# A change to a kernel

A Trainium2 kernel in raw Bass. Each change is traced through the code before it is run; then its result is given, and at the end why.

## The inputs

The reference program's inputs, by name, type and shape:

~~~text
x: float32 [6250, 128]
src: int32 [200000]
dst: int32 [200000]
L0_gnn_w: float32 [256, 128]
L0_gnn_a: float32 [128, 1]
L1_gnn_W: float32 [128, 128]
L1_gnn_A_left: float32 [4, 32, 1]
L1_gnn_A_right: float32 [4, 32, 1]
L1_gnn_residual_projection: float32 [128, 128]
~~~

## The kernel

This version passes the check below. Parts that the changes do not touch are left out, as marked.

~~~python
from contextlib import ExitStack
import concourse.bass as bass
from concourse import mybir
F32 = mybir.dt.float32
BF16 = mybir.dt.bfloat16
I32 = mybir.dt.int32
U32 = mybir.dt.uint32
ALU = mybir.AluOpType
ACT = mybir.ActivationFunctionType
AX = mybir.AxisListType
RMAX = bass.bass_isa.ReduceOp.max
P = 128
C = 128
# ... lines 14 to 55 left out
NBK = 49
PAIRS = 25
SCORE_COLS = 32
GX = 7
# ... lines 60 to 78 left out
def bin_windows(nc, k, PQ, rows, wide_rows, src_rows, X, x, src, dst, e0):
    NB, RING, E = NBK, 3, dst.shape[0]
    LANE_G, BLK_G, SUB_B, SUB_T, SPREADS = 8, 7, 7, 6, 4
    HALF, LATE = W_T // 2, 8
    EARLY = W_T - LATE
    SAME, FIRST, SECOND = 37 * W_T, FIRST_WINDOWS, 4
    F32R = mybir.dt.float32r
    with Stage(nc) as ctx:
        def sb(name, shape, dt=F32):
            return ctx.enter_context(nc.sbuf_tensor(f"bin_{name}", shape, dt))
# ... lines 89 to 124 left out
        with nc.Block() as block:
# ... lines 126 to 151 left out
            def _(dve):
# ... lines 153 to 166 left out
                def find(n):
                    if n >= RING:
                        dve.wait_ge(s["base"], n - RING + 1)
                        dve.wait_ge(s["payload"], n - RING + 1)
# ... lines 171 to 193 left out
                def sum_rank(n):
# ... lines 195 to 198 left out
                    nc.vector.tensor_reduce(rank_sum[:, n % 2, :], rank_ps, AX.X, ALU.add).then_inc(s["rank_summed"], 1)
# ... lines 200 to 237 left out
            def _(pe):
# ... lines 239 to 245 left out
                def rank(n):
# ... lines 247 to 258 left out
                    halves = eq.rearrange("p (h x) -> p h x", h=2)
# ... lines 260 to 295 left out
                def project(n):
                    pe.wait_ge(s["x_in_sbuf"], n + 1)
                    if n >= 2:
                        pe.wait_ge(s["low"], n - 1)
                    nc.tensor.matmul(prod[:, n % 2, 0:2 * C], xt[:, n % 2, :], k.w0, start=True, stop=False, skip_group_check=True
                                     ).then_inc(s["product"], 1)
                def take_off(n):
                    if n == 0:
                        pe.wait_ge(s["const"], 1)
                    pe.wait_ge(s["high"], n + 1)
# ... lines 306 to 322 left out
            def _(act):
                def spread_key(n):
# ... lines 325 to 335 left out
                    nc.scalar.copy(key_b, k.key[:, n, :].unsqueeze(2).to_broadcast([P, W_T, HALF])).then_inc(s["key_spread"], 1)
                def take_base(n):
# ... lines 338 to 340 left out
                    nc.scalar.copy(base_sum[:], base_ps).then_inc(s["base_summed"], 1)
# ... lines 342 to 348 left out
                def place_late(n):
# ... lines 350 to 352 left out
                    nc.scalar.activation(lanes[:, EARLY:W_T], far[:], ACT.Relu, scale=-1.0, bias=k.one_col[:]).then_inc(s["late_lanes"], 1)
# ... lines 354 to 359 left out
                def take_raw(n):
# ... lines 361 to 366 left out
                    nc.scalar.copy(raw[:, n % 2, :], slots_ps).then_inc(s["raw"], 1)
                def take_bytes(n):
# ... lines 369 to 372 left out
                    nc.scalar.copy(as_bytes[0:2 * NB, n % 2, :], turned).then_inc(s["bytes"], 1)
                def take_x(n):
# ... lines 375 to 377 left out
                    nc.scalar.copy(xt[:, n % 2, :], xps).then_inc(s["x_in_sbuf"], 1)
                def take_high(n):
                    act.wait_ge(s["product"], n + 1)
                    nc.scalar.copy(PQ[:, n, 0, :], prod[:, n % 2, 0:2 * C]).then_inc(s["high"], 1)
                def take_low(n):
                    act.wait_ge(s["rest"], n + 1)
                    nc.scalar.copy(PQ[:, n, 1, :], prod[:, n % 2, 0:2 * C]).then_inc(s["low"], 1)
# ... lines 385 to 409 left out
def score_edges(nc, k, PQ, rows, e0, den_out, flag, edges):
    NB, PER = NBK, 13
    R = PAIRS * PER
    HOTS, EARLY, RING, LANES = 3, 3, 4, 3
# ... lines 414 to 421 left out
    with Stage(nc) as ctx:
        def sb(name, shape, dt=F32):
            return ctx.enter_context(nc.sbuf_tensor(f"sc_{name}", shape, dt))
# ... lines 425 to 434 left out
        hot = sb("onehot", [P, HOTS, 4, 2, 2, P], F32R)
# ... lines 436 to 438 left out
        lane_pairs = sb("lane_pairs", [P, 2, 2, NB, 2], BF16)
# ... lines 440 to 444 left out
        halves = (slice(0, PAIRS), slice(PAIRS, NB))
# ... lines 446 to 486 left out
        with nc.Block() as block:
            @block.sync
            def _(sp):
                for pair in range(PAIRS):
# ... lines 491 to 493 left out
                    for j in range(2 if pair == 0 else 0, 6):
                        if pair >= 1 or j >= 2:
                            used = last_group_step(pair, j - 2) if j >= 2 else last_group_step(pair - 1, j + 4)
                            sp.wait_ge(s["hot"], used + 1)
                            sp.wait_ge(s["away"], late_steps(used + 1))
                        load_score_rows(sp, k, rows, pair, j, 8, got[:, j % 2], loaded[j % 2])
                    if pair >= 1:
                        sp.wait_ge(s["hot"], last_group_step(pair - 1, 6) + 1)
                    load_score_rows(sp, k, rows, pair, 6, 1, last_got[:], last_loaded)
            @block.vector
            def _(dve):
                ch = Chain(dve, s["chain"])
                def make(r):
# ... lines 507 to 511 left out
                    nc.vector.tensor_scalar(hot[:, r % HOTS, 0:early, :, 0:nw, :], bytes_of(r)[:, 0:early, :, 0:nw, :],
                                            k.part1[:, 0:1], None, ALU.is_equal).then_inc(s["hot"], 1)
# ... lines 514 to 520 left out
                def take_rest(pair):
                    n0, nw = 2 * pair, (2 if pair < PAIRS - 1 else 1)
                    dve.wait_ge(s["part_high"], pair + 1)
                    if pair >= 1:
                        dve.wait_ge(s["part_middle"], pair)
                        dve.wait_ge(s["parts"], pair)
                    nc.vector.tensor_tensor(rest[:, 0:nw], e0[:, n0:n0 + nw, 0:NB], ep[:, pair % 2, 0:nw, :, 0], ALU.subtract
                                            ).then_inc(s["part_rest"], 1)
                def take_low(pair):
                    nw = 2 if pair < PAIRS - 1 else 1
                    dve.wait_ge(s["part_middle"], pair + 1)
                    nc.vector.tensor_tensor(ep[:, pair % 2, 0:nw, :, 2], rest[:, 0:nw], ep[:, pair % 2, 0:nw, :, 1], ALU.subtract
                                            ).then_inc(s["parts"], 1)
                def lane_hot(pair, i):
                    c = pair * DEN + i
                    o, b0 = den_items(pair)[i]
                    if c >= LANES:
                        dve.wait_ge(s["added"], c - LANES + 1)
                    if i == 0:
                        dve.wait_ge(s["staged"], pair + 1)
                    compare_lanes(nc, k, ohs[:, c % LANES], lane_pairs[:, pair % 2, o, b0:b0 + GX, :]).then_inc(s["lane_hot"], 1)
# ... lines 542 to 559 left out
                for r in range(LAST):
# ... lines 561 to 575 left out
                    for pair in due("low", r):
                        take_low(pair)
# ... lines 578 to 581 left out
                nc.vector.tensor_reduce(den_out[:, 0:NB], nps[:, 0:3 * NB].rearrange("p (i q) -> p i q", q=3), AX.X, ALU.add)
            @block.tensor
            def _(pe):
                def gather(r):
                    pair, step, b0, w, nw = of(r)
                    pe.wait_ge(s["hot"], r + 1)
# ... lines 588 to 590 left out
                    for u in range(0, w, 2):
# ... lines 592 to 594 left out
                        for b in range(u, u + v):
                            for q in range(2):
                                nc.tensor.matmul(z[:, b, 0:nw, :], PQ[:, b0 + b, q, 0:C], hot[:, r % HOTS, b, 0, 0:nw, :],
                                                 start=(b == u and q == 0), stop=False)
                        for n in range(nw):
                            for q in range(2):
                                ins = nc.tensor.matmul(z[:, u:u + v, n, :], PQ[:, 2 * pair + n, q, C:2 * C], hot[:, r % HOTS, u:u + v, 1, n, :],
                                                       start=False, stop=(n == nw - 1 and q == 1))
                    ins.then_inc(s["z"], 1)
                def dot(pair, j):
# ... lines 605 to 607 left out
                    for q in range(4 if j < 6 else 1):
                        zu = zl[:, (steps_of(pair) + 2 * j + q // 2) % RING, q % 2 * 512:(q % 2 + 1) * 512].rearrange("p (b n l) -> p b n l", n=2, l=P)
# ... lines 610 to 621 left out
                def add(pair, i):
# ... lines 623 to 627 left out
                    for b in range(GX):
                        at = 3 * (b0 + b)
                        ins = nc.tensor.matmul(nps[:, at:at + 3], ohs[:, c % LANES, b, :], ep[:, pair % 2, o, b0 + b, :],
                                               start=False, stop=False, skip_group_check=True)
                    ins.then_inc(s["added"], 1)
                pe.wait_ge(s["const"], 1)
                for r in range(LAST + 1):
# ... lines 635 to 643 left out
                    pair, step = divmod(r - 2, PER)
# ... lines 645 to 652 left out
            def _(act):
                def make(r):
# ... lines 655 to 664 left out
                    nc.scalar.activation(hot[:, r % HOTS, EARLY, :, 0:nw, :], away[:, :, 0:nw, :], ACT.Relu,
                                         bias=k.one_col[:, 0:1], scale=-1.0).then_inc(s["late_hot"], 1)
                def positive(r):
                    pair, step, b0, w, nw = of(r)
                    act.wait_ge(s["z"], r + 1)
                    if r >= RING:
                        of_pair, of_step = divmod(r - RING, PER)
                        act.wait_ge(s["dotted"], group_of(of_pair, of_step // 2) + 1)
                    z = zps[:, r % 2].rearrange("p (b n l) -> p b n l", n=2, l=P)[:, 0:w, 0:nw, :]
                    y = zl[:, r % RING].rearrange("p (b n l) -> p b n l", n=2, l=P)[:, 0:w, 0:nw, :]
                    nc.scalar.activation(y, z, ACT.Relu, scale=1.0 - ALPHA).then_inc(s["positive"], 1)
                def keep(pair):
# ... lines 677 to 679 left out
                    nc.scalar.copy(dots[:], dps[:, pair % 2, :]).then_inc(s["kept"], 1)
                def exponent(pair):
                    act.wait_ge(s["turned"], pair + 1)
                    for o in range(2 if pair < PAIRS - 1 else 1):
                        t = tps[:].rearrange("p (u o) r -> p u o r", o=2)
                        for u in range(2):
                            nc.scalar.activation(
                                e0[:, 2 * pair + o, u:48:2].rearrange("p (j q) -> p j q", q=4),
                                t[:, u, o, :].rearrange("p (q j) -> p j q", j=SCORE_COLS)[:, 0:6, :], ACT.Exp)
                        ins = nc.scalar.activation(e0[:, 2 * pair + o, 48:49], t[:, 0, o, 6:7], ACT.Exp)
                    ins.then_inc(s["exp"], 1)
                def take_high(pair):
                    n0, nw = 2 * pair, (2 if pair < PAIRS - 1 else 1)
                    act.wait_ge(s["exp"], pair + 1)
                    if pair >= 2:
                        act.wait_ge(s["added"], (pair - 1) * DEN)
                    nc.scalar.copy(ep[:, pair % 2, 0:nw, :, 0], e0[:, n0:n0 + nw, 0:NB]).then_inc(s["part_high"], 1)
                def take_middle(pair):
                    nw = 2 if pair < PAIRS - 1 else 1
                    act.wait_ge(s["part_rest"], pair + 1)
                    nc.scalar.copy(ep[:, pair % 2, 0:nw, :, 1], rest[:, 0:nw]).then_inc(s["part_middle"], 1)
                def stage(pair):
# ... lines 702 to 704 left out
                    nc.scalar.copy(lane_pairs[:, pair % 2, 0:nw], k.SL[:, 0, 2 * pair:2 * pair + nw, 0:NB].unsqueeze(3)
                                   .to_broadcast([P, nw, NB, 2])).then_inc(s["staged"], 1)
                act.wait_ge(s["const"], 1)
                make(0)
                for r in range(LAST):
                    if r + 1 < R and of(r + 1)[3] > EARLY:
                        make(r + 1)
                    if 1 <= r <= R:
                        positive(r - 1)
                    for pair in due("keep", r):
                        keep(pair)
                    for pair in due("exponent", r):
                        exponent(pair)
                    for pair in due("stage", r):
                        stage(pair)
                    for pair in due("high", r):
                        take_high(pair)
                    for pair in due("middle", r):
                        take_middle(pair)
def compare_lanes(nc, k, out, lanes):
    pairs = [P, GX, P // 2, 2]
    return nc.vector.tensor_tensor(out.rearrange("p i (u v) -> p i u v", v=2),
                                   k.iota_b[:].rearrange("p (u v) -> p u v", v=2).unsqueeze(1).to_broadcast(pairs),
                                   lanes.unsqueeze(2).to_broadcast(pairs), ALU.is_equal)
# ... lines 729 to 735 stand in the diff
        def sb(name, shape, dt=F32):
            return ctx.enter_context(nc.sbuf_tensor(f"l0_{name}", shape, dt))
        def ps(name, shape, dt=F32):
# ... lines 739 to 752 stand in the diff
        def chunk(c):
            return slice(c * GX, (c + 1) * GX)
        def wait_scaled(eng, c):
            late = len([i for i in BY_SCALAR if i <= c])
            if c in BY_SCALAR:
                eng.wait_ge(s["scaled_late"], late)
            else:
                eng.wait_ge(s["scaled"], c + 1 - late)
        with nc.Block() as block:
            @block.sync
            def _(sp):
                for u in range(R):
                    n, g = divmod(u, PER)
                    if u >= LOADS:
                        sp.wait_ge(s["hot"], u - LOADS + 1)
                    sp.dma_start(got[:, u % LOADS], src_rows[n, g * GX:(g + 1) * GX].rearrange("b l -> (b l)").partition_broadcast(P)
                                 ).then_inc(loaded[u % LOADS], 16)
            @block.vector
            def _(dve):
                ch = Chain(dve, s["chain"])
                def scale(c):
                    nc.vector.tensor_tensor(xs[:, chunk(c), :], X[:, chunk(c), :],
                                            rden[:, chunk(c)].unsqueeze(2).to_broadcast([P, GX, C]), ALU.mult).then_inc(s["scaled"], 1)
                def part_rest(c):
                    wait_scaled(dve, c)
                    dve.wait_ge(s["part_high"], c + 1)
                    nc.vector.tensor_tensor(xs[:, chunk(c), :], xs[:, chunk(c), :], parts[:, chunk(c), 0, :], ALU.subtract
                                            ).then_inc(s["part_rest"], 1)
                def part_low(c):
                    dve.wait_ge(s["part_middle"], c + 1)
                    nc.vector.tensor_tensor(parts[:, chunk(c), 2, :], xs[:, chunk(c), :], parts[:, chunk(c), 1, :], ALU.subtract
                                            ).then_inc(s["part_low"], 1)
                def make(u):
                    dve.wait_ge(loaded[u % LOADS], 16 * (u // LOADS + 1))
                    if u >= RING:
                        dve.wait_ge(s["gathered"], u - RING + 1)
                    nc.vector.tensor_scalar(hot[:, u % RING].rearrange("p i l -> p (i l)"), got[:, u % LOADS], k.part1[:, 0:1],
                                            None, ALU.is_equal).then_inc(s["hot"], 1)
                def weigh(t):
                    n, g = divmod(t, PER)
# ... lines 793 to 805 stand in the diff
                def average(n):
                    dve.wait_ge(s["stats"], n + 1)
# ... lines 808 to 824 stand in the diff
                    if c < PER:
                        part_rest(c)
                    if c - 1 < PER:
# ... lines 828 to 859 stand in the diff
                    n, g = divmod(t, PER)
                    pe.wait_ge(s["hot"], t + 1)
                    if n == 0:
# ... lines 863 to 868 stand in the diff
                                                   parts[:, g * GX + i, q, :], start=(q == 0), stop=(q == 2))
# ... lines 870 to 883 stand in the diff
                        gather(t + 2)
                    if t >= 0:
                        add_up(t)
            @block.scalar
            def _(act):
                def scale(c):
                    for b in range(c * GX, (c + 1) * GX):
                        ins = nc.scalar.activation(xs[:, b, :], X[:, b, :], ACT.Copy, scale=rden[:, b:b + 1])
                    ins.then_inc(s["scaled_late"], 1)
                def part_high(c):
                    wait_scaled(act, c)
                    nc.scalar.copy(parts[:, chunk(c), 0, :], xs[:, chunk(c), :]).then_inc(s["part_high"], 1)
# ... lines 896 to 911 stand in the diff
                    nc.scalar.copy(lane_pairs[:, n % 2], k.SL[:, 1, n, 0:NB].unsqueeze(2).to_broadcast([P, NB, 2])
                                   ).then_inc(s["staged"], 1)
                stage(0)
                act.wait_ge(s["chain"], 2)
                part_high(0)
                scale(2)
                part_high(1)
                part_middle(0)
                part_high(2)
                part_middle(1)
                part_high(3)
                part_middle(2)
                for t in range(R):
                    c = t + 4
                    if c < PER:
                        if c in BY_SCALAR:
                            scale(c)
# ... lines 929 to 936 stand in the diff
    return S[:, 10:45, :].rearrange("p b c -> p (b c)").bitcast(BF16).rearrange("p (u a x) -> p u a x", u=AHEAD_1, a=2)
def place_of_rows(k, got, S, u):
    if u < LOADS_1:
        return got[:, u], k.rows_loaded[u], 16
    if u < LOADS_1 + AHEAD_1:
        return rows_ahead(S)[:, u - LOADS_1], k.rows_ahead[u - LOADS_1], 16
    turn, slot = divmod(u - LOADS_1 - AHEAD_1, LOADS_1)
    return got[:, slot], k.rows_loaded[slot], 16 * (turn + 2)
def load_rows(sp, k, got, S, wide_rows, u):
    b, g = divmod(u, NBK // GX)
    to, arrives, _ = place_of_rows(k, got, S, u)
    sp.dma_start(to.rearrange("p a x -> p (a x)"),
                 wide_rows[g, 2 * b:2 * b + 2].rearrange("a i l -> (a i l)").partition_broadcast(P)).then_inc(arrives, 16)
def norm_and_project(nc, k, X, mean_var, hp, R, got, S, wide_rows):
    NB, PER = NBK, 3
    HW, W = C + 2 * HEADS, 2 * C + 2 * HEADS
    G = -(-NB // PER)
    with Stage(nc) as ctx:
        def sb(name, shape, dt=F32):
            return ctx.enter_context(nc.sbuf_tensor(f"np_{name}", shape, dt))
        def ps(name, shape):
            return ctx.enter_context(nc.psum_tensor(f"np_{name}", shape, F32))
        s = {n: ctx.semaphore("np_" + n) for n in (
            "chain", "deviation", "normed", "turned", "turned_in_sbuf", "product", "high", "kept", "rest", "middle", "low")}
# ... lines 961 to 969 left out
        with nc.Block() as block:
# ... lines 971 to 975 left out
            def _(dve):
                ch = Chain(dve, s["chain"])
                def norm(g):
                    for b in range(g * PER, g * PER + count(g)):
                        ins = nc.vector.tensor_scalar(X[:, b, :], X[:, b, :], mean_var[:, b, 0:1], rstd[:, b:b + 1], ALU.subtract, ALU.mult)
                    ins.then_inc(s["normed"], 1)
                def take_rest(g):
                    dve.wait_ge(s["high"], g + 1)
                    if g >= 2:
                        dve.wait_ge(s["low"], g - 1)
                    nc.vector.tensor_tensor(rest[:, g % 2, 0:count(g), :], product(g), hp[:, blocks(g), 0, :], ALU.subtract
                                            ).then_inc(s["rest"], 1)
                def take_low(g):
                    dve.wait_ge(s["middle"], g + 1)
                    nc.vector.tensor_tensor(hp[:, blocks(g), 2, :], rest[:, g % 2, 0:count(g), :], hp[:, blocks(g), 1, :],
                                            ALU.subtract).then_inc(s["low"], 1)
# ... lines 992 to 997 left out
                for g in range(G + 1):
                    if g + 2 < G:
                        norm(g + 2)
                    if g < G:
                        take_rest(g)
                    if g >= 1:
                        take_low(g - 1)
# ... lines 1005 to 1029 left out
            def _(act):
                def take_turned(g):
# ... lines 1032 to 1034 left out
                    nc.scalar.copy(xt[:, g % 2, 0:count(g), :], tps[:, g % 2, 0:count(g) * C].rearrange("p (i c) -> p i c", c=C)
                                   ).then_inc(s["turned_in_sbuf"], 1)
                def take_high(g):
                    act.wait_ge(s["product"], g + 1)
                    nc.scalar.copy(hp[:, blocks(g), 0, :], product(g)).then_inc(s["high"], 1)
                def keep(g):
                    nc.scalar.copy(R[:, blocks(g), :], rps[:, g % 2, 0:count(g) * C].rearrange("p (i c) -> p i c", c=C)
                                   ).then_inc(s["kept"], 1)
                def take_middle(g):
                    act.wait_ge(s["rest"], g + 1)
                    nc.scalar.copy(hp[:, blocks(g), 1, :], rest[:, g % 2, 0:count(g), :]).then_inc(s["middle"], 1)
# ... lines 1046 to 1048 left out
                for g in range(G):
                    if g + 1 < G:
                        take_turned(g + 1)
                    take_high(g)
                    keep(g)
                    take_middle(g)
def layer1(nc, k, hp, got, wide_rows, spare, X, S, den4):
    NB, PER, AHEAD = NBK, NBK // GX, 9
    R = NB * PER
    RING = AHEAD + 2
    CW, HP, FIRST = C + HEADS, 3 * HEADS, 28
    SPLIT, F32R = 3, mybir.dt.float32r
    with Stage(nc) as ctx:
        def sb(name, shape, dt=F32):
            return ctx.enter_context(nc.sbuf_tensor(f"l1_{name}", shape, dt))
        def ps(name, shape, dt=F32):
            return ctx.enter_context(nc.psum_tensor(f"l1_{name}", shape, dt))
        s = {n: ctx.semaphore("l1_" + n) for n in (
            "chain", "const", "hot", "scored", "absent", "first_read", "last_read", "first_lifted", "last_lifted", "top", "all", "negated", "exp", "staged", "lane", "lane_wide", "gathered",
            "messages", "last_message", "weights", "high", "low", "added", "taken", "summed")}
        hot = sb("onehot", [P, RING + 2, GX, P], BF16)
        src_hot, dst_hot = hot[:, 0:2], hot[:, 2:]
        win = sb("lane_pairs", [P, 2, NB, 2], BF16)
# ... lines 1072 to 1074 left out
        lane, lane_wide = sb("lane", [P, 2, GX, P], BF16), sb("lane_wide", [P, 2, GX, P], F32R)
        halves, lows = sb("message_halves", [P, 2, SPLIT, 2, CW], F32R), sb("low_sums", [P, 2, CW])
        msg = spare[:, 0:2 * GX * CW].rearrange("p (h i c) -> p h i c", h=2, c=CW)
        gps = ps("gathered", [P, 2, 1024])
        sps = ps("scores", [P, 2, 512])
        acc = ps("acc", [P, 2, 512])
        with nc.Block() as block:
            @block.sync
            def _(sp):
                for u in range(LOADS_1 + AHEAD_1, R):
                    turn = (u - LOADS_1 - AHEAD_1) // LOADS_1
                    sp.wait_ge(s["hot"], u - LOADS_1 + 1 if turn else u - LOADS_1 - AHEAD_1 + 1)
                    load_rows(sp, k, got, S, wide_rows, u)
            @block.vector
            def _(dve):
                ch = Chain(dve, s["chain"])
                def make(u):
                    rows, arrived, count = place_of_rows(k, got, S, u)
                    dve.wait_ge(arrived, count)
                    if u >= RING:
                        dve.wait_ge(s["gathered"], u - RING + 1)
# ... lines 1096 to 1098 left out
                    nc.vector.tensor_scalar(hot[:, at:to + 1:to - at].rearrange("p a i l -> p a (i l)"), rows,
                                            k.part1[:, 0:1], None, ALU.is_equal).then_inc(s["hot"], 1)
                def take_scores(b, bank, i, j):
                    nc.vector.tensor_reduce(
                        parts[:, i:j, :], sps[:, bank, 0:(j - i) * HP].rearrange("p (i q e) -> p i e q", q=3, e=HEADS),
                        AX.X, ALU.add).then_inc(s["last_read" if bank else "first_read"], 1)
# ... lines 1105 to 1129 left out
                def weigh(t):
                    b, g = divmod(t, PER)
                    dve.wait_ge(s["gathered"], t + 1)
                    if g == 0:
                        dve.wait_ge(s["exp"], b + 1)
                    if t >= 2:
                        dve.wait_ge(s["added"], t - 1)
# ... lines 1137 to 1141 left out
                    ).then_inc(s["messages"], 1)
                def take_low(t):
                    dve.wait_ge(s["high"], t + 1)
                    nc.vector.tensor_tensor(halves[:, t % 2, :, 1, :], msg[:, t % 2, 0:SPLIT, :], halves[:, t % 2, :, 0, :],
                                            ALU.subtract).then_inc(s["low"], 1)
                def find_lanes(t):
                    b, g = divmod(t, PER)
                    dve.wait_ge(s["staged"], b + 1)
                    if t >= 2:
                        dve.wait_ge(s["lane_wide"], t - 1)
                    compare_lanes(nc, k, lane[:, t % 2], win[:, b % 2, g * GX:(g + 1) * GX, :]).then_inc(s["lane"], 1)
# ... lines 1153 to 1173 left out
                dve.wait_ge(s["taken"], NB)
# ... lines 1175 to 1177 left out
            def _(pool):
                def add_low(b):
                    pool.wait_ge(s["taken"], b + 1)
                    nc.gpsimd.tensor_tensor(S[:, b, :], S[:, b, :], lows[:, b % 2, 0:C], ALU.add)
                    nc.gpsimd.tensor_tensor(den4[:, b, :], den4[:, b, :], lows[:, b % 2, C:CW], ALU.add).then_inc(s["summed"], 1)
# ... lines 1183 to 1190 left out
            def _(pe):
                def exclude(b, bank, i, j):
                    nc.tensor.matmul(sps[:, bank, 0:(j - i) * HP].rearrange("p (i c) -> p i c", c=HP)[:, :, 0:HEADS], never[:],
                                     absent[:, b % 2, i:j].unsqueeze(2).to_broadcast([P, j - i, HEADS]), start=True, stop=False,
                                     skip_group_check=True)
                def add_scores(u):
# ... lines 1197 to 1206 left out
                    pe.wait_ge(s["hot"], u + 1)
                    for i in range(GX):
# ... lines 1209 to 1211 left out
                        nc.tensor.matmul(o, dst_hot[:, u % RING, i, :], hp[:, n, :, C + HEADS:C + 2 * HEADS], start=False, stop=False,
                                         skip_group_check=True)
# ... lines 1214 to 1216 left out
                def gather(t):
# ... lines 1218 to 1224 left out
                    ins.then_inc(s["gathered"], 1)
                def add_up(t):
                    b, g = divmod(t, PER)
                    pe.wait_ge(s["messages"], t + 1)
                    pe.wait_ge(s["weights"], t + 1)
                    pe.wait_ge(s["lane_wide"], t + 1)
                    if g == 0 and b >= 2:
                        pe.wait_ge(s["taken"], b - 1)
# ... lines 1233 to 1237 left out
                    pe.wait_ge(s["low"], t + 1)
                    for i in range(SPLIT):
                        last = g == PER - 1 and i == SPLIT - 1
                        ins = nc.tensor.matmul(acc[:, b % 2, 0:2 * CW], lane_wide[:, t % 2, i, :],
                                               halves[:, t % 2, i].rearrange("p h c -> p (h c)"), start=False, stop=last,
                                               skip_group_check=True)
                    ins.then_inc(s["added"], 1)
# ... lines 1245 to 1253 left out
            def _(act):
                def stage(b):
                    if b >= 2:
                        act.wait_ge(s["lane"], (b - 1) * PER)
                    nc.scalar.copy(win[:, b % 2], k.SL[:, 0, 0:NB, b].unsqueeze(2).to_broadcast([P, NB, 2])).then_inc(s["staged"], 1)
                def find_absent(b):
                    if b >= 2:
                        act.wait_ge(s["scored"], (b - 1) * PER)
                    nc.scalar.activation(absent[:, b % 2], k.SL[:, 0, 0:NB, b], ACT.Relu, scale=-1.0).then_inc(s["absent"], 1)
                def exponent(b):
# ... lines 1264 to 1266 left out
                    nc.scalar.activation(neg[:, b % 2:b % 2 + 1], k.m_all[:, b:b + 1], ACT.Copy, scale=-1.0).then_inc(s["negated"], 1)
# ... lines 1268 to 1273 left out
                def copy_weights(t):
# ... lines 1275 to 1277 left out
                    if t >= 2:
                        act.wait_ge(s["added"], t - 1)
                    nc.scalar.copy(msg[:, t % 2, :, C:CW], weight[:, b % 2, g * GX:(g + 1) * GX, :]).then_inc(s["weights"], 1)
                def widen(t):
                    act.wait_ge(s["lane"], t + 1)
                    nc.scalar.copy(lane_wide[:, t % 2], lane[:, t % 2]).then_inc(s["lane_wide"], 1)
                def take_high(t):
                    act.wait_ge(s["messages"], t + 1)
                    act.wait_ge(s["weights"], t + 1)
                    nc.scalar.copy(halves[:, t % 2, :, 0, :], msg[:, t % 2, 0:SPLIT, :]).then_inc(s["high"], 1)
# ... lines 1288 to 1294 left out
                def take(b):
                    act.wait_ge(s["added"], (b + 1) * PER)
                    if b >= 2:
                        act.wait_ge(s["summed"], b - 1)
                    nc.scalar.copy(lows[:, b % 2, :], acc[:, b % 2, CW:2 * CW])
                    nc.scalar.copy(S[:, b, :], acc[:, b % 2, 0:C])
                    nc.scalar.copy(den4[:, b, :], acc[:, b % 2, C:CW]).then_inc(s["taken"], 1)
# ... lines 1302 to 1322 left out
class General:
# ... lines 1324 to 1329 left out
        def sb(name, shape, dt=F32):
            return ctx.enter_context(nc.sbuf_tensor(f"{tag}_{name}", shape, dt))
# ... lines 1332 to 1348 left out
    def prepare(self, nc, k, ctx, src, dst):
# ... lines 1350 to 1355 left out
        with nc.Block() as block:
# ... lines 1357 to 1362 left out
            def _(act):
                act.wait_ge(ready, 1)
                for acc in self.accs:
                    act.dma_start(self.blocks(acc), zero[:]).then_inc(zs, 16)
# ... lines 1367 to 1378 left out
def general_project(nc, k, g, name, X, weights, stores):
    width = weights.shape[1]
    tag = f"{g.tag}_{name}"
    with Stage(nc) as ctx:
# ... lines 1383 to 1386 left out
        picked, turned, xt_ok, mul, staged, stored = (pair(n) for n in (
            "picked", "turned_ok", "turned_in_sbuf", "product", "staged", "stored"))
        PER = 16 * len(stores)
        with nc.Block() as block:
# ... lines 1391 to 1398 left out
            def _(pe):
# ... lines 1400 to 1402 left out
                with pe.Fori(0, k.NI // 2) as it:
                    for h in range(2):
# ... lines 1405 to 1408 left out
                        pe.wait_ge(staged[h], it + 1)
# ... lines 1410 to 1412 left out
            def _(act):
                for h in range(2):
                    act.sem_inc(xt_ok[h], 1)
                    act.sem_inc(staged[h], 1)
                with act.Fori(0, k.NI // 2) as it:
                    for h in range(2):
                        act.wait_ge(turned[h], it + 2)
                        act.wait_ge(mul[h], it + 1)
                        nc.scalar.copy(xt[:, h, :], g.bank_a[:, h, 0:C]).then_inc(xt_ok[h], 1)
                        act.wait_ge(mul[h], it + 2)
                        nc.scalar.copy(stage[:, h, :], g.bank_b[:, h, 0:width]).then_inc(staged[h], 1)
                        act.wait_ge(staged[h], it + 2)
# ... lines 1425 to 1427 left out
def general_scores(nc, k, g, tab_a, tab_b, width, combine, steps):
    with Stage(nc) as ctx:
        def pair(n):
            return [ctx.semaphore(f"{g.tag}_score_{n}{h}") for h in range(2)]
        idx_ready, gathered, used = (pair(n) for n in ("indices", "gathered", "used"))
        chain = ctx.semaphore(f"{g.tag}_score_chain")
        PER = 16 * 2 * G
        with nc.Block() as block:
# ... lines 1436 to 1444 left out
            def _(pool):
                with pool.Fori(0, g.ITERS) as it:
                    for h in range(2):
# ... lines 1448 to 1450 left out
                        for q in range(G):
                            for rows, idx, tab in ((g.ga, g.idx_a, tab_a), (g.gb, g.idx_b, tab_b)):
# ... lines 1453 to 1455 left out
                                ).then_inc(gathered[h], 16)
            @block.vector
            def _(dve):
# ... lines 1459 to 1461 left out
                with dve.Fori(0, g.ITERS) as it:
                    ch.enter(it)
                    for h in range(2):
                        dve.wait_ge(gathered[h], (it + 1) * PER)
# ... lines 1466 to 1468 left out
def general_denominators(nc, k, g, weight, heads, prepare_weights, den):
    HI, K = k.NI, 4
    L, W = g.T // (2 * K), heads * HI
    with Stage(nc) as ctx:
        def sb(name, shape, dt=F32):
            return ctx.enter_context(nc.sbuf_tensor(f"{g.tag}_den_{name}", shape, dt))
# ... lines 1475 to 1480 left out
        hot, taken = ([sem(f"{n}{h}") for h in range(2)] for n in ("onehot", "taken"))
        with nc.Block() as block:
# ... lines 1483 to 1486 left out
            def _(dve):
# ... lines 1488 to 1494 left out
                for h in range(2):
                    dve.sem_inc(hot[h], 1)
                with dve.Fori(0, L) as it:
                    ch.enter(it)
                    for h in range(2):
                        t0 = it * (2 * K) + h * K
                        dve.wait_ge(taken[h], it + 1)
                        dve.wait_ge(hot[1 - h], it + h + 1)
# ... lines 1503 to 1513 left out
                        ins.then_inc(hot[h], 1)
# ... lines 1515 to 1518 left out
            def _(pe):
                pe.wait_ge(zeros, 1)
                nc.tensor.matmul(g.bank_c[:, 0:W], k.ones[:], zero[:], start=True, stop=False).then_inc(opened, 1)
                for h in range(2):
                    pe.sem_inc(taken[h], 1)
                with pe.Fori(0, L) as it:
                    for h in range(2):
                        pe.wait_ge(hot[h], it + 2)
# ... lines 1527 to 1529 left out
                        ins.then_inc(taken[h], 1)
                nc.tensor.matmul(g.bank_c[:, 0:W], k.ones[:], zero[:], start=False, stop=True).then_inc(closed, 1)
def general_sums(nc, k, g, table, pick, key, weigh, S, R):
    with Stage(nc) as ctx:
        def sb(name, shape, dt=F32):
            return ctx.enter_context(nc.sbuf_tensor(f"{g.tag}_sum_{name}", shape, dt))
# ... lines 1536 to 1540 left out
        idx_ready, gathered, msg_ready, diag_ready, rows_ready, same_ready, summed, out_ready = (pair(n) for n in (
# ... lines 1542 to 1544 left out
        PER, STEPS = 16 * G, 7
# ... lines 1546 to 1548 left out
        with nc.Block() as block:
            @block.scalar
            def _(act):
                for h in range(2):
                    act.sem_inc(out_ready[h], 1)
                with act.Fori(0, g.ITERS) as it:
# ... lines 1555 to 1558 left out
                    for h in range(2):
                        act.wait_ge(summed[h], it + 2)
                        for c in range(COPIES):
                            act.wait_ge(scattered[c], it * (16 * SPI) + 16)
                        nc.scalar.copy(g.gb[0:EP, h], sums).then_inc(out_ready[h], 1)
            @block.gpsimd
            def _(pool):
                for c in range(COPIES):
                    pool.dma_start(g.accs[c][g.NP:g.NP + P], k.S_zero[:, 0, :]).then_inc(scattered[c], 16)
                with pool.Fori(0, g.ITERS) as it:
                    for h in range(2):
# ... lines 1570 to 1572 left out
                        for q in range(G):
# ... lines 1574 to 1576 left out
                            ).then_inc(gathered[h], 16)
# ... lines 1578 to 1592 left out
            def _(dve):
# ... lines 1594 to 1597 left out
                with dve.Fori(0, g.ITERS) as it:
                    ch.enter(it)
                    for h in range(2):
# ... lines 1601 to 1608 left out
                        dve.wait_ge(summed[1 - h], it + h + 1)
# ... lines 1610 to 1622 left out
                        dve.wait_ge(gathered[h], (it + 1) * PER)
# ... lines 1624 to 1626 left out
            def _(pe):
                for h in range(2):
                    pe.sem_inc(summed[h], 1)
                with pe.Fori(0, g.ITERS) as it:
                    for h in range(2):
# ... lines 1632 to 1644 left out
                        ins.then_inc(summed[h], 1)
        first, others, added = sem("first_loaded"), sem("others_loaded"), sem("added")
        with nc.Block() as block:
            @block.sync
            def _(sp):
                sp.dma_start(S[:], g.blocks(g.accs[0])).then_inc(first, 16)
                for c in range(1, COPIES):
                    if c > 1:
                        sp.wait_ge(added, c - 1)
# ... lines 1654 to 1656 left out
            def _(dve):
                dve.wait_ge(first, 16)
                for c in range(1, COPIES):
                    dve.wait_ge(others, 16 * c)
                    nc.vector.tensor_tensor(S[:], S[:], R[:], ALU.add).then_inc(added, 1)
                    dve.wait_ge(added, c)
# ... lines 1663 to 1697 left out
def general_layer1(nc, k, src, dst, X, S, R, den4):
    with Stage(nc) as ctx:
# ... lines 1700 to 1715 left out
        with nc.Block() as block:
            @block.vector
            def _(dve):
                nc.vector.tensor_reduce(top[0:EP, 0:1], flat, AX.X, ALU.max).then_inc(mx, 1)
# ... lines 1720 to 1750 left out
def load_and_place(nc, k, sb, X, x, src, dst, w0, a0, w1, a_left, a_right, w_res):
    N, E = x.shape[0], dst.shape[0]
# ... lines 1753 to 1762 left out
    with Stage(nc) as ctx:
# ... lines 1764 to 1768 left out
        with nc.Block() as block:
# ... lines 1770 to 1793 left out
            def _(dve):
# ... lines 1795 to 1816 left out
                nc.vector.tensor_reduce(count[0:SAMPLED], less[0:SAMPLED], AX.X, ALU.add).then_inc(s["counted"], 1)
# ... lines 1818 to 1839 left out
                nc.tensor.matmul(wpsum[:, 0:NW], k.ones[0:SAMPLED, :], count[0:SAMPLED, :], start=True, stop=True).then_inc(s["summed"], 1)
# ... lines 1841 to 1847 left out
    NB = k.NI
# ... lines 1849 to 1859 left out
    NB = k.NI
# ... lines 1861 to 1895 left out
def elu_and_norm(nc, k, X, S, R, den4, eps, out):
    NB, PER, BANKS, N = NBK, 4, 8, out.shape[0]
    G = -(-NB // PER)
    BATCHES = ((0, 4), (4, 8), (8, G))
    BY_VECTOR = (10, 11, 12)
    with Stage(nc) as ctx:
        def sb(name, shape, dt=F32):
            return ctx.enter_context(nc.sbuf_tensor(f"fin_{name}", shape, dt))
# ... lines 1904 to 1906 left out
        stats = sb("stats", [P, NB, 6])
# ... lines 1908 to 1925 left out
        with nc.Block() as block:
# ... lines 1927 to 1937 left out
            def _(dve):
# ... lines 1939 to 1945 left out
                    nc.vector.tensor_tensor(flat(S, g), flat(S, g), flat(R, g), ALU.add).then_inc(s["summed"], 1)
# ... lines 1947 to 1950 left out
                def add_input(g):
                    dve.wait_ge(s["elu"], g + 1 - BANKS)
                    nc.vector.tensor_tensor(flat(X, g), flat(X, g), flat(S, g), ALU.add).then_inc(s["added_late"], 1)
                def measure(g):
                    if g < BANKS:
                        dve.wait_ge(s["added"], g + 1)
                    else:
                        dve.wait_ge(s["added_late"], g + 1 - BANKS)
                    for i in range(count(g)):
                        ins = nc.vector.bn_stats(stats[:, g * PER + i, :], before_norm(g, i))
                    ins.then_inc(s["stats"], 1)
# ... lines 1962 to 2038 left out
            def _(act):
# ... lines 2040 to 2053 left out
                def norm(g):
                    for i in range(count(g)):
                        n = g * PER + i
                        ins = nc.scalar.activation(X[:, n, :], before_norm(g, i), ACT.Identity,
                                                   scale=rstd[:, n:n + 1], bias=shift[:, n:n + 1])
# ... lines 2059 to 2074 left out
def gnn_program(nc, x, src, dst, w0, a0, w1, a_left, a_right, w_res, out):
    N, E = x.shape[0], src.shape[0]
# ... lines 2077 to 2080 left out
    with Stage(nc) as ctx:
        def sb(name, shape, dt=F32):
            return ctx.enter_context(nc.sbuf_tensor(name, shape, dt))
        X = sb("X", [P, k.NI, C])
# ... lines 2085 to 2093 left out
        k.stored = [ctx.semaphore(f"rows_stored{h}") for h in range(2)]
# ... lines 2095 to 2102 left out
        e0 = sb("e0", [P, k.NI, k.NI])
# ... lines 2104 to 2126 left out
        S, R, den4 = sb("S", [P, k.NI, C]), sb("R", [P, k.NI, C]), sb("den4", [P, k.NI, HEADS])
# ... lines 2128 to 2163 left out
~~~

## The check

Each version is built for the chip and then run in the instruction-level simulator with its race detector on. The run must end, and the outputs must be finite and agree with the reference within bounds. A version can fail by a data race, a semaphore race, a deadlock, NaN or inf, wrong values, a read of memory that it has not written, or a refusal by the build. The simulator fills memory that was never written with NaN and refuses most reads of bytes that still belong to an earlier tile.

## Change 1, to the kernel above

~~~diff
--- before.py
+++ after.py
@@ -729,7 +729,7 @@
 def layer0_sums(nc, k, parts, xs, den, src_rows, e0, X, S, mean_var):
     NB, PER = NBK, NBK // GX
     R = NB * PER
-    RING, LOADS, KEPT = 4, 5, 3
+    RING, LOADS, KEPT, SPLIT, BY_VECTOR, BANK = 4, 5, 3, 5, 2, 4
     BY_SCALAR = (2, 4, 6)
     F32R = mybir.dt.float32r
     with Stage(nc) as ctx:
@@ -739,14 +739,14 @@
             return ctx.enter_context(nc.psum_tensor(f"l0_{name}", shape, dt))
         s = {n: ctx.semaphore("l0_" + n) for n in (
             "chain", "scaled", "scaled_late", "part_high", "part_rest", "part_middle", "part_low",
-            "hot", "staged", "lane", "lane_wide", "gathered", "messages", "high", "low", "added", "taken", "summed", "stats")}
+            "hot", "staged", "lane", "lane_wide", "gathered", "messages", "late_messages", "high", "low", "added", "taken", "summed", "stats")}
         loaded = [ctx.semaphore(f"l0_loaded{h}") for h in range(LOADS)]
         rden = sb("rden", [P, k.NI])
         got = sb("got", [P, LOADS, GX * P], BF16)
         hot = sb("src_onehot", [P, RING, GX, P], BF16)
-        lane, lane_wide = sb("lane", [P, 2, GX, P], BF16), sb("lane_wide", [P, 2, GX, P], F32R)
+        lane, lane_wide = sb("lane", [P, KEPT, GX, P], BF16), sb("lane_wide", [P, KEPT, GX, P], F32R)
         lane_pairs = sb("lane_pairs", [P, 2, NB, 2], BF16)
-        msg, halves = sb("messages", [P, KEPT, GX, C]), sb("message_halves", [P, KEPT, GX, 2, C], F32R)
+        msg, halves = sb("messages", [P, KEPT, GX, C]), sb("message_halves", [P, KEPT, SPLIT, 2, C], F32R)
         stats = sb("stats", [P, 2, 6])
         gps = ps("gathered", [P, 2, 1024])
         acc = ps("acc", [P, 2, 512])
@@ -793,13 +793,19 @@
                     dve.wait_ge(s["gathered"], t + 1)
                     if t >= KEPT:
                         dve.wait_ge(s["low"], t - KEPT + 1)
-                    nc.vector.tensor_tensor(msg[:, t % KEPT], gps[:, t % 2, 0:GX * P].rearrange("p (i c) -> p i c", i=GX),
-                                            e0[:, n, g * GX:(g + 1) * GX].unsqueeze(2).to_broadcast([P, GX, C]), ALU.mult
+                    nc.vector.tensor_tensor(msg[:, t % KEPT, 0:BY_VECTOR], gps[:, t % 2, 0:BY_VECTOR * P].rearrange("p (i c) -> p i c", i=BY_VECTOR),
+                                            e0[:, n, g * GX:g * GX + BY_VECTOR].unsqueeze(2).to_broadcast([P, BY_VECTOR, C]), ALU.mult
                                             ).then_inc(s["messages"], 1)
+                def take_low(t):
+                    dve.wait_ge(s["high"], t + 1)
+                    nc.vector.tensor_tensor(halves[:, t % KEPT, :, 1, :], msg[:, t % KEPT, 0:SPLIT], halves[:, t % KEPT, :, 0, :],
+                                            ALU.subtract).then_inc(s["low"], 1)
                 def take(n):
                     dve.wait_ge(s["added"], (n + 1) * PER)
-                    nc.vector.tensor_reduce(S[:, n, :], acc[:, n % 2, 0:2 * C].rearrange("p (q c) -> p c q", q=2), AX.X, ALU.add
-                                            ).then_inc(s["taken"], 1)
+                    nc.vector.tensor_tensor(X[:, n, :], X[:, n, :], acc[:, n % 2, 0:C], ALU.add).then_inc(s["taken"], 1)
+                def take_rest(n):
+                    dve.wait_ge(s["taken"], n + 1)
+                    nc.vector.tensor_tensor(X[:, n, :], X[:, n, :], acc[:, n % 2, C:2 * C], ALU.add).then_inc(s["summed"], 1)
                 def measure(n):
                     dve.wait_ge(s["summed"], n + 1)
                     nc.vector.bn_stats(stats[:, n % 2, :], X[:, n, :]).then_inc(s["stats"], 1)
@@ -808,17 +814,17 @@
                     nc.vector.bn_aggr(mean_var[:, n, :], stats[:, n % 2, :])
                 def find_lanes(t):
                     n, g = divmod(t, PER)
-                    if t >= 2:
-                        dve.wait_ge(s["lane_wide"], t - 1)
+                    if t >= KEPT:
+                        dve.wait_ge(s["lane_wide"], t - KEPT + 1)
                     if g == 0:
                         dve.wait_ge(s["staged"], n + 1)
-                    compare_lanes(nc, k, lane[:, t % 2], lane_pairs[:, n % 2, g * GX:(g + 1) * GX, :]).then_inc(s["lane"], 1)
+                    compare_lanes(nc, k, lane[:, t % KEPT], lane_pairs[:, n % 2, g * GX:(g + 1) * GX, :]).then_inc(s["lane"], 1)
                 ch.link(nc.vector.tensor_scalar(den, den, 1.1754944e-38, None, ALU.max))
                 ch.link(nc.vector.reciprocal(rden[:], den))
                 scale(0)
                 scale(1)
                 part_rest(0)
-                for t in range(-3, R):
+                for t in range(-3, R + 1):
                     c = t + 4
                     if c + 1 < PER and c + 1 not in BY_SCALAR:
                         scale(c + 1)
@@ -828,32 +834,33 @@
                         part_low(c - 1)
                     if t + 3 < R:
                         make(t + 3)
-                    if t >= 0:
+                    if 0 <= t < R:
                         weigh(t)
-                        find_lanes(t)
+                    if t >= 1:
+                        take_low(t - 1)
+                    if 0 <= t + 1 < R:
+                        find_lanes(t + 1)
+                    if t >= PER and t % PER == 2:
+                        take(t // PER - 1)
                     if t >= PER and t % PER == 3:
-                        take(t // PER - 1)
+                        take_rest(t // PER - 1)
+                    if t >= PER and t % PER == 4:
+                        measure(t // PER - 1)
                     if t >= PER and t % PER == 5:
-                        measure(t // PER - 1)
-                    if t >= PER and t % PER == 6:
                         average(t // PER - 1)
                 take(NB - 1)
+                take_rest(NB - 1)
                 measure(NB - 1)
                 average(NB - 1)
             @block.gpsimd
             def _(pool):
-                def take_low(t):
-                    pool.wait_ge(s["high"], t + 1)
-                    nc.gpsimd.tensor_tensor(halves[:, t % KEPT, :, 1, :], msg[:, t % KEPT], halves[:, t % KEPT, :, 0, :], ALU.subtract
-                                            ).then_inc(s["low"], 1)
-                def add_input(n):
-                    pool.wait_ge(s["taken"], n + 1)
-                    nc.gpsimd.tensor_tensor(X[:, n, :], X[:, n, :], S[:, n, :], ALU.add).then_inc(s["summed"], 1)
+                def widen(t):
+                    pool.wait_ge(s["lane"], t + 1)
+                    if t >= KEPT:
+                        pool.wait_ge(s["added"], t - KEPT + 1)
+                    nc.gpsimd.tensor_copy(lane_wide[:, t % KEPT], lane[:, t % KEPT]).then_inc(s["lane_wide"], 1)
                 for t in range(R):
-                    take_low(t)
-                    if t >= PER and t % PER == 3:
-                        add_input(t // PER - 1)
-                add_input(NB - 1)
+                    widen(t)
             @block.tensor
             def _(pe):
                 def gather(t):
@@ -863,6 +870,7 @@
                         pe.wait_ge(s["part_low"], g + 1)
                     if t >= 2:
                         pe.wait_ge(s["messages"], t - 1)
+                        pe.wait_ge(s["late_messages"], t - 1)
                     for i in range(GX):
                         for q in range(3):
                             ins = nc.tensor.matmul(gps[:, t % 2, i * P:(i + 1) * P], hot[:, t % RING, i, :],
@@ -870,14 +878,19 @@
                     ins.then_inc(s["gathered"], 1)
                 def add_up(t):
                     n, g = divmod(t, PER)
+                    pe.wait_ge(s["late_messages"], t + 1)
                     pe.wait_ge(s["lane_wide"], t + 1)
                     if g == 0 and n >= 2:
-                        pe.wait_ge(s["taken"], n - 1)
+                        pe.wait_ge(s["summed"], n - 1)
+                    for i in range(SPLIT, GX):
+                        nc.tensor.matmul(acc[:, n % 2, 0:C], lane_wide[:, t % KEPT, i, :].bitcast(F32), msg[:, t % KEPT, i, :],
+                                         start=(g == 0 and i == SPLIT), stop=False, skip_group_check=True)
                     pe.wait_ge(s["low"], t + 1)
-                    for i in range(GX):
-                        ins = nc.tensor.matmul(acc[:, n % 2, 0:2 * C], lane_wide[:, t % 2, i, :],
-                                               halves[:, t % KEPT, i].rearrange("p h c -> p (h c)"), start=(g == 0 and i == 0),
-                                               stop=(g == PER - 1 and i == GX - 1))
+                    for i in range(SPLIT):
+                        last = g == PER - 1 and i == SPLIT - 1
+                        ins = nc.tensor.matmul(acc[:, n % 2, 0:2 * C], lane_wide[:, t % KEPT, i, :],
+                                               halves[:, t % KEPT, i].rearrange("p h c -> p (h c)"), start=False, stop=last,
+                                               skip_group_check=True)
                     ins.then_inc(s["added"], 1)
                 for t in range(-2, R):
                     if t + 2 < R:
@@ -896,16 +909,21 @@
                 def part_middle(c):
                     act.wait_ge(s["part_rest"], c + 1)
                     nc.scalar.copy(parts[:, chunk(c), 1, :], xs[:, chunk(c), :]).then_inc(s["part_middle"], 1)
-                def widen(t):
-                    act.wait_ge(s["lane"], t + 1)
-                    if t >= 2:
-                        act.wait_ge(s["added"], t - 1)
-                    nc.scalar.copy(lane_wide[:, t % 2], lane[:, t % 2]).then_inc(s["lane_wide"], 1)
-                def take_high(t):
-                    act.wait_ge(s["messages"], t + 1)
+                def weigh_late(t):
+                    n, g = divmod(t, PER)
+                    act.wait_ge(s["gathered"], t + 1)
                     if t >= KEPT:
                         act.wait_ge(s["added"], t - KEPT + 1)
-                    nc.scalar.copy(halves[:, t % KEPT, :, 0, :], msg[:, t % KEPT]).then_inc(s["high"], 1)
+                    for i in (*range(BANK, GX), *range(BY_VECTOR, BANK)):
+                        if i == BY_VECTOR:
+                            act.wait_ge(s["messages"], t + 1)
+                        b = g * GX + i
+                        ins = nc.scalar.activation(msg[:, t % KEPT, i, :], gps[:, t % 2, i * P:(i + 1) * P], ACT.Copy,
+                                                   scale=e0[:, n, b:b + 1])
+                    ins.then_inc(s["late_messages"], 1)
+                def take_high(t):
+                    act.wait_ge(s["late_messages"], t + 1)
+                    nc.scalar.copy(halves[:, t % KEPT, :, 0, :], msg[:, t % KEPT, 0:SPLIT]).then_inc(s["high"], 1)
                 def stage(n):
                     if n >= 2:
                         act.wait_ge(s["lane"], (n - 1) * PER)
@@ -929,8 +947,8 @@
                         part_high(c)
                     if c - 1 < PER:
                         part_middle(c - 1)
+                    weigh_late(t)
                     take_high(t)
-                    widen(t)
                     if t % PER == 3 and t // PER + 1 < NB:
                         stage(t // PER + 1)
 def rows_ahead(S):
~~~

### Trace

1. The hunks, all in `layer0_sums`, with NB = 49, GX = PER = 7, R = 343.
- Constants: SPLIT = 5, BY_VECTOR = 2, BANK = 4.
- New semaphore `late_messages`. `lane` and `lane_wide` get 3 slots. `halves` keeps 5 of 7 blocks.
- Vector `weigh` writes `msg` blocks 0:2 only. `take_low` moves to Vector. `take` and `take_rest` add `acc` into `X`.
- `find_lanes` uses ring KEPT. The Vector loop runs to t = R with new phases.
- GpSimd loses `take_low` and `add_input` and gains `widen`.
- `gather` waits on `late_messages`.
- `add_up` multiplies blocks 5 and 6 in fp32 from `msg`, then blocks 0 to 4 from `halves`. It waits on `summed`.
- Scalar loses `widen` and gains `weigh_late`. `take_high` is shortened.

2. Space. Per partition, `lane` grows 1792 bytes, `lane_wide` grows 3584, and `halves` shrinks 3·2·2·128·4 = 6144. The total falls, and PSUM is unchanged.

3. Banks of `gps`. A slot is 1024 fp32, two banks: blocks 0 to 3, then blocks 4 to 6. The Trainium skill, "PSUM — Partial Sum Buffer", states that two engines on one bank and quadrant collide, reads included. Vector `weigh(t)` reads columns 0:256, the first bank. `weigh_late(t)` reads i = 4, 5, 6 in the second bank, then `act.wait_ge(s["messages"], t + 1)` comes before i = 2, 3. The first bank is therefore read in turn. `gather(t + 2)` waits `messages` and `late_messages` at t + 1 before it rewrites the slot. The `late_messages` increment sits on i = 3, last on a FIFO engine.

4. The `msg` ring against `take_high` and `take_low`. Vector `weigh(t)` waits `low` ≥ t − 2, so `take_low(t − 3)` is complete, and it waited `high`. `weigh_late(t)` waits `added` ≥ t − 2, and `add_up(t − 3)` waited `low` ≥ t − 2 and read blocks 5 and 6. At t = 3, slot 0, that is `added` ≥ 1. Both overwrites are covered.

5. `take_high(t)` loses two waits. `messages` ≥ t + 1 and `added` ≥ t − 2 are both waited by Scalar inside `weigh_late(t)`, directly before. Its read of blocks 2 to 4 waits `late_messages` ≥ t + 1 on its own engine. `take_low(t)` waits `high` ≥ t + 1, which carries the `messages`, `late_messages` and `added` order, so its write to `halves[..., 1, :]` follows `add_up(t − 3)`.

6. Lanes. `find_lanes(t + 1)` runs for t = −1 to 341, giving 343 increments. `find_lanes(3)` waits `lane_wide` ≥ 1 before it reuses slot 0. `widen(t)` waits `lane` ≥ t + 1 and `added` ≥ t − 2. Both operands are SBUF, which GpSimd may touch, and the passing GpSimd `take_low` already wrote the F32R `halves`. Each `widen` reads only what Vector wrote, so no Q7 core reads another core's output. `stage(n)` waits `lane` ≥ (n − 1)·7 and fills slot n % 2 as before.

7. Can the waits cycle? Vector step t waits in `weigh(t)` on `gathered` ≥ t + 1 and `low` ≥ t − 2, then in `take_low(t − 1)` on `high` ≥ t. Scalar step t − 1 needs `messages` ≥ t and `added` ≥ t − 3, both earlier. Tensor issues `gather(t + 2)` and then `add_up(t)`, which needs `low` ≥ t + 1 from Vector step t + 1. There `weigh(t + 1)` needs from Tensor only `gather(t + 1)`, already issued. `make(t + 3)` waits `gathered` ≥ t, also earlier. `find_lanes(7)` at step 6 needs `staged` ≥ 2, from Scalar step 3. `take(0)` at step 9 needs `added` ≥ 7, that is `low` ≥ 7 from step 7. `add_up(14)` waits `summed` ≥ 1, given at step 10. At t = 343, `take_low(342)` runs and 343 % 7 = 0 fires nothing else. The tail then handles n = 48. At the start, `part_low(g)` is issued at t = g − 3, ahead of `gather(g)`. No cycle appears.

8. Accumulation in `acc`. Each slot is one bank. The first matmul, g = 0 and i = 5, has start=True on columns 0:128. By the same skill page this clears the written-bits of the whole bank. The i = 0 matmul then adds onto 0:128 and overwrites 128:256, where the bits are clear. Later matmuls add everywhere. Columns 0:128 hold the highs and the fp32 blocks, 128:256 hold the lows, and both are added to `X`. The value matches the old X + (high + low) up to rounding. The fp32 operands are both fp32 after `.bitcast(F32)`. The lines of `layer1` that would show the same form are left out.

9. Reuse of `acc`. `add_up(14)` waits `summed` ≥ 1, which follows `take_rest(0)`, the last reader of slot 0. `take_rest` waits `taken`, and `measure` waits `summed`. Vector alone reads `acc` while Tensor writes the other bank. `S` is no longer written here. `layer1` `take` overwrites `S[:, b, :]` before `add_low` reads it, and `rows_ahead(S)` is filled by DMA.

10. The write to `X` against its earlier readers. `take(n)` waits `added` ≥ 7(n + 1). `add_up(6)` follows `gather(6)`, which waited `part_low` ≥ 7. That follows `part_middle`, `part_rest` and `wait_scaled` for every chunk, so the `scale` reads on both engines are ordered first.

11. The `msg` blocks 5 and 6, read by Tensor. `add_up(t)` waits `late_messages` ≥ t + 1 before the read. The next writer is `weigh_late(t + 3)`, which waits `added` ≥ t + 1. That increment is on the last matmul, and matmuls complete in program order. Vector no longer writes these blocks.

12. `stats` and `mean_var`. `measure(n)` at phase 4 and `average(n)` at phase 5 keep the wait on `stats`. `measure(n + 2)` rewrites the slot that `average(n)` read, and `bn_aggr` has no increment. This is a write after a read on the Vector engine, fourteen steps later, and the write is gated by `summed` ≥ n + 3, whose increment is on `take_rest(n + 2)`, a Vector instruction issued after `average(n)`. Each semaphore that the change touches is incremented by compute instructions of a single engine, so no wait on it can be met by different increments.

13. Operand legality and one open point. `take` has one PSUM input. `scale=e0[:, n, b:b + 1]` is a [P, 1] fp32 pointer. `lane_wide` is now read both as F32R and, through a bitcast, as fp32. It holds zeros and ones, so the values are exact either way. The Trainium skill does not say whether the build restricts a GpSimd copy from bf16 into float32r.

14. Weighing. No printed line shows a race, a cycle or an unwritten read. The riskiest new access is Scalar's read of blocks 2 and 3 in the bank that Vector also reads, closed by `act.wait_ge(s["messages"], t + 1)`. Next is the overwrite of `acc` columns 128:256, closed by the bank-wide clear of the start=True matmul. The remaining doubt is a build refusal of the float32r forms. The forecast is a pass.

Verdict before the run: it passes the check (chance of passing: 80 in 100).

### Result

The version passed the check. It also gave the right result on a Trainium2 chip.

## Why change 1 passed

A near version failed with a data race:

~~~text
PsumBankConflict: PSUM bank conflict (core 0): DVE READ(l0_gathered) and the earlier Activation READ(l0_gathered) both use PSUM bank 0, partitions 0-31, and nothing orders them: the earlier instruction is Activation instruction #2279 and engine DVE is only synchronized with Activation instructions through #2277.
Prior Instruction I-42303 : ACT Activation out=[dt.float32@l0_messages_set+384:[[2688, 128], [1, 128]]] in=[dt.float32@l0_gathered_set+384:[[2048, 128], [1, 128]], 0, dt.float32@e0_set+3:[[2500, 128], [1, 1]], 0] func=ActivationFunctionType.Copy 
[cut]
~~~

From that version to this one:

~~~diff
--- before.py
+++ after.py
@@ -730,5 +730,5 @@
     NB, PER = NBK, NBK // GX
     R = NB * PER
-    RING, LOADS, KEPT, SPLIT, BY_VECTOR = 4, 5, 3, 5, 2
+    RING, LOADS, KEPT, SPLIT, BY_VECTOR, BANK = 4, 5, 3, 5, 2, 4
     BY_SCALAR = (2, 4, 6)
     F32R = mybir.dt.float32r
@@ -915,5 +915,7 @@
                     if t >= KEPT:
                         act.wait_ge(s["added"], t - KEPT + 1)
-                    for i in range(BY_VECTOR, GX):
+                    for i in (*range(BANK, GX), *range(BY_VECTOR, BANK)):
+                        if i == BY_VECTOR:
+                            act.wait_ge(s["messages"], t + 1)
                         b = g * GX + i
                         ins = nc.scalar.activation(msg[:, t % KEPT, i, :], gps[:, t % 2, i * P:(i + 1) * P], ACT.Copy,
@@ -921,5 +923,4 @@
                     ins.then_inc(s["late_messages"], 1)
                 def take_high(t):
-                    act.wait_ge(s["messages"], t + 1)
                     act.wait_ge(s["late_messages"], t + 1)
                     nc.scalar.copy(halves[:, t % KEPT, :, 0, :], msg[:, t % KEPT, 0:SPLIT]).then_inc(s["high"], 1)
~~~

The tightest place is `gps`, which now has two readers. A slot holds 1024 fp32, two banks: blocks 0 to 3, then blocks 4 to 6. Vector's `weigh` reads blocks 0 and 1, and Scalar's `weigh_late` reads blocks 2 and 3 of the same bank. The rule comes from the Trainium skill, "PSUM — Partial Sum Buffer": two engines on one bank and quadrant collide, even when both only read and the columns differ. Before the change only Vector read `gps`.

In the near version `weigh_late` ran `range(BY_VECTOR, GX)`, and the wait on `messages` came only in `take_high`, after those reads. At t = 0 both readers were released by `gathered` alone, and the later waits on `low` and `added` concern step t − 3, so they do not order the two reads of step t. The message names the Scalar side: `l0_gathered_set+384` is block 3 of slot 0, in bank 0, and `e0_set+3` gives n = 0, b = 3, so t = 0. The DVE instruction is not printed, but `weigh` is Vector's only read of `gps`, and `weigh(2)` follows `gather(2)`, which waits `late_messages` ≥ 1; that leaves `weigh(0)`.

This version puts `act.wait_ge(s["messages"], t + 1)` under `if i == BY_VECTOR`, so blocks 2 and 3 are read after Vector has finished. Blocks 4 to 6 go first, from the bank that Vector never reads. The wait has moved out of `take_high` but still precedes it on the same engine. `gather` waits on `messages` and `late_messages` before it rewrites the slot.

The trace in hindsight. Step 3 decided it: it placed blocks 0 to 3 in one bank and closed the two reads with the wait on `messages`, the line the near version lacked there.

Step 12 miscounts "fourteen steps later": `average(n)` runs at t = 7n + 12 and `measure(n + 2)` at t = 7n + 25, thirteen steps, and fewer for the tail's `measure(48)`. The conclusion stands.

Step 9's closing on `S` rested partly on left-out lines that issue the early row loads. The result settles step 13's doubt: the build accepts GpSimd's copy into float32r and the `.bitcast(F32)` matmul, and the chip run was right.

To carry over. When a change splits the reading of one PSUM tile between Vector and Scalar, map each engine's columns to 512-fp32 banks, and check that a semaphore orders the two reads wherever they share a bank, even on disjoint columns.
